# Rework of the expert-phase SBUF layout: staging of the last two experts' second weights, single gather operand buffers, double-buffered transposed rows, and the order of the hand-over from weight preparation to the expert loop

A Trainium2 kernel in raw Bass, reviewed for correctness before it was run.

## The reference

~~~python
import numpy as np
import jax
import jax.numpy as jnp
def _softmax(x, axis=-1):
    return jax.nn.softmax(x, axis=axis)
def _gelu(x):
    return jax.nn.gelu(x, approximate=True)
def _silu(x):
    return jax.nn.silu(x)
def _sigmoid(x):
    return jax.nn.sigmoid(x)
def _layernorm(x, axis=-1, eps=1e-05):
    m = jnp.mean(x, axis=axis, keepdims=True)
    v = jnp.var(x, axis=axis, keepdims=True)
    return (x - m) / jnp.sqrt(v + eps)
def _scatter_add(tgt, idx, src, axis=0):
    return tgt.at[idx].add(src)
def _segment_sum(src, seg, n):
    return jax.ops.segment_sum(src, seg, n)
kernel_name = 'mk_seq_preln_d1_jaxref_r4_332231'
def setup_inputs(seed: int=0):
    np.random.seed(seed)
    _w = jnp.asarray
    def _L0_attn_setup():
        import jax, jax.numpy as jnp
        import numpy as np
        B, S, QD = (2, 1024, 512)
        H, D = (32, 64)
        INNER = H * D
        key = jax.random.key(seed)
        ks = jax.random.split(key, 6)
        scale = 1.0 / np.sqrt(QD)
        return {'hidden_states': jax.random.normal(ks[0], (B, S, QD), dtype=jnp.float32), 'Wq': jax.random.normal(ks[1], (QD, INNER), dtype=jnp.float32) * scale, 'Wk': jax.random.normal(ks[2], (QD, INNER), dtype=jnp.float32) * scale, 'Wv': jax.random.normal(ks[3], (QD, INNER), dtype=jnp.float32) * scale, 'Wo': jax.random.normal(ks[4], (INNER, QD), dtype=jnp.float32) * (1.0 / np.sqrt(INNER)), 'bo': jax.random.normal(ks[5], (QD,), dtype=jnp.float32) * 0.01}
    _L0_attn_in = _L0_attn_setup()
    def _L0_ffn_setup():
        import jax, jax.numpy as jnp
        import numpy as np
        E, TOP_K, D, H = (8, 2, 512, 352)
        B, S = (2, 512)
        key = jax.random.key(seed)
        ks = jax.random.split(key, 8)
        x = jax.random.normal(ks[0], (B, S, D), dtype=jnp.float32)
        gate_w = jax.random.normal(ks[1], (E, D), dtype=jnp.float32) * (1.0 / np.sqrt(D))
        gate_b = jax.random.normal(ks[2], (E,), dtype=jnp.float32) * 0.01
        bias = jnp.zeros((E,), dtype=jnp.float32)
        w1 = jax.random.normal(ks[3], (E, H, D), dtype=jnp.float32) * (1.0 / np.sqrt(D))
        b1 = jax.random.normal(ks[4], (E, H), dtype=jnp.float32) * 0.01
        w2 = jax.random.normal(ks[5], (E, D, H), dtype=jnp.float32) * (1.0 / np.sqrt(H))
        b2 = jax.random.normal(ks[6], (E, D), dtype=jnp.float32) * 0.01
        return {'x': x, 'gate_w': gate_w, 'gate_b': gate_b, 'bias': bias, 'w1': w1, 'b1': b1, 'w2': w2, 'b2': b2}
    _L0_ffn_in = _L0_ffn_setup()
    _d = {'L0_attn_hidden_states': _L0_attn_in['hidden_states'], 'L0_attn_Wq': _L0_attn_in['Wq'], 'L0_attn_Wk': _L0_attn_in['Wk'], 'L0_attn_Wv': _L0_attn_in['Wv'], 'L0_attn_Wo': _L0_attn_in['Wo'], 'L0_attn_bo': _L0_attn_in['bo'], 'L0_ffn_gate_w': _L0_ffn_in['gate_w'], 'L0_ffn_gate_b': _L0_ffn_in['gate_b'], 'L0_ffn_bias': _L0_ffn_in['bias'], 'L0_ffn_w1': _L0_ffn_in['w1'], 'L0_ffn_b1': _L0_ffn_in['b1'], 'L0_ffn_w2': _L0_ffn_in['w2'], 'L0_ffn_b2': _L0_ffn_in['b2']}
    _x0 = _d['L0_attn_hidden_states']
    _d['L0_attn_hidden_states'] = jax.random.normal(jax.random.fold_in(jax.random.key(seed), 1), (1, 2048, 512), dtype=_x0.dtype)
    del _x0
    return _d
def reference(L0_attn_hidden_states, L0_attn_Wq, L0_attn_Wk, L0_attn_Wv, L0_attn_Wo, L0_attn_bo, L0_ffn_gate_w, L0_ffn_gate_b, L0_ffn_bias, L0_ffn_w1, L0_ffn_b1, L0_ffn_w2, L0_ffn_b2):
    def _L0_attn_ref(hidden_states, Wq, Wk, Wv, Wo, bo):
        import jax, jax.numpy as jnp
        import numpy as np
        B, S, QD = (2, 1024, 512)
        H, D = (32, 64)
        INNER = H * D
        b, s, _ = hidden_states.shape
        def proj(W):
            return (hidden_states @ W).reshape(b, s, H, D).transpose(0, 2, 1, 3)
        q = jax.nn.relu(proj(Wq))
        k = jax.nn.relu(proj(Wk))
        v = proj(Wv)
        kv = jnp.einsum('bhsd,bhse->bhde', k, v)
        qkv = jnp.einsum('bhsd,bhde->bhse', q, kv)
        key_sum = k.sum(axis=2)
        normalizer = jnp.einsum('bhsd,bhd->bhs', q, key_sum)
        normalizer = jnp.clip(normalizer, 1e-06, None)[..., None]
        out = qkv / normalizer
        out = out.transpose(0, 2, 1, 3).reshape(b, s, INNER)
        return out @ Wo + bo
    def _L0_ffn_ref(x, gate_w, gate_b, bias, w1, b1, w2, b2):
        import jax, jax.numpy as jnp
        import numpy as np
        E, TOP_K, D, H = (8, 2, 512, 352)
        B, S = (2, 512)
        b, s, d = x.shape
        xf = x.reshape(-1, d)
        scores = xf @ gate_w.T + gate_b + bias
        top_scores, top_idx = jax.lax.top_k(scores, TOP_K)
        gates = jax.nn.softmax(top_scores, axis=-1)
        comb = jnp.sum(jax.nn.one_hot(top_idx, E, dtype=gates.dtype) * gates[..., None], axis=1)
        h = jax.nn.silu(jnp.einsum('td,ehd->teh', xf, w1) + b1)
        y = jnp.einsum('teh,edh->ted', h, w2) + b2
        out = jnp.einsum('ted,te->td', y, comb)
        return out.reshape(b, s, d)
    x = L0_attn_hidden_states
    x = x + _L0_attn_ref(_layernorm(x, axis=-1), L0_attn_Wq, L0_attn_Wk, L0_attn_Wv, L0_attn_Wo, L0_attn_bo)
    x = x + _L0_ffn_ref(_layernorm(x, axis=-1), L0_ffn_gate_w, L0_ffn_gate_b, L0_ffn_bias, L0_ffn_w1, L0_ffn_b1, L0_ffn_w2, L0_ffn_b2)
    return x
_drawn_inputs = setup_inputs
def setup_inputs(seed=0):
    import zlib
    import numpy as np
    out = dict(_drawn_inputs(seed))
    spreads = {'L0_ffn_bias': (0.0, 0.1)}
    factors = {'L0_ffn_b1': 8.0, 'L0_ffn_b2': 8.0}
    for name, (base, spread) in spreads.items():
        noise = np.random.default_rng([zlib.crc32(name.encode()), seed]).standard_normal(out[name].shape)
        drawn = base * np.exp(spread * noise) if base else spread * noise
        out[name] = jnp.asarray(drawn.astype(out[name].dtype))
    for name, factor in factors.items():
        out[name] = (out[name] * factor).astype(out[name].dtype)
    return out
~~~

## The kernel before

This version passed the check below.

Parts that the change does not touch are left out, as marked.

~~~python
from contextlib import ExitStack
import concourse.bass as bass
from concourse import mybir
F32 = mybir.dt.float32
F32R = mybir.dt.float32r
BF16 = mybir.dt.bfloat16
F16 = mybir.dt.float16
I32 = mybir.dt.int32
U16 = mybir.dt.uint16
U32 = mybir.dt.uint32
ALU = mybir.AluOpType
ACT = mybir.ActivationFunctionType
AX_X = mybir.AxisListType.X
ds = bass.ds
P = 128
T = 2048
D = 512
INNER = 2048
HD = 64
NT = T // P
FB = D // P
CW = 512
NC = INNER // CW
CB = CW // P
HC = CW // HD
NP = INNER // P
E = 8
H = 352
EH = E * H
HB = 3
HR = H - 2 * P
W1T = EH // P
NS = T * 2 // P + E - 1
TW = NS + 1
EROWS = T // P + 1
MROWS = E * EROWS + 1
ZROWS = -(-MROWS // 10)
ZEROED = 10 * ZROWS
FAR = 1e30
EPS = 1e-5
KB = 1024
BASE = 16512
def block_kernel(nc, x, Wq, Wk, Wv, Wo, bo, gate_w, gate_b, gbias, w1, b1, w2, b2, out):
    xnT_dram = nc.dram_tensor("xnT_dram", (NT, P, D), F32, kind="Internal").ap()
    xr_dram = nc.dram_tensor("xr_dram", (ZEROED * P, 2 * D), U16, kind="Internal").ap()
    meta_dram = nc.dram_tensor("meta_dram", (MROWS * P, 2), F32, kind="Internal").ap()
# ... lines 47 to 76 left out
    WQ_HI, WQ_LO = (104, 112, 120, 96), (64, 72, 80, 88)
# ... lines 78 to 122 left out
    tile_expert = sb("tile_expert", TW, M0 + 7392, I32)
    b1T = sb("b1T", HB * E, M0 + 7552)
    b2T = sb("b2T", FB * E, M0 + 7712)
    zero = sb("zero", D, 198 * KB)
    zero16 = sb("zero16", D, 198 * KB + 512, U16)
    w1_hi = sb("w1_hi", FB * EH, 0, F32R)
    w1_lo = sb("w1_lo", FB * EH, 44 * KB, F32R)
    w2_hi = sb("w2_hi", E * HB * D, 88 * KB, F32R)
    w2_lo = sb("w2_lo", E * HB * D, 136 * KB, F32R)
    w1_at = [(n * KB) for n in (152, 154, 156, 158, 190, 192, *range(104, 122, 2), 134, 136, 194, 182, 184, 186, 188)]
    w1_in = [sb(f"w1_in{k}", D, w1_at[k]) for k in range(W1T)]
    W2C = H + 1
    W2M = 156 * KB - 128
    w2_at = [122 * KB, 122 * KB + 5664, W2M + 5664, W2M, W2M + 2 * 5664, W2M + 3 * 5664,
             184 * KB, 184 * KB + 5664]
    w2_in = [sb(f"w2_in{e}", FB * W2C, w2_at[e]) for e in range(E)]
    meta_src = sb("meta_src", 2 * P, M0 + 1024)
    meta_in = sb("meta_in", 2 * P, M0 + 3072)
    R2 = 196 * KB
    used = [R2]
    def small_sb(name, cols, dt=F32):
        at_ = used[0]
        used[0] += -(-(2 if dt is BF16 else 4) * cols // 32) * 32
        assert used[0] <= R2 + 4 * KB
# ... lines 147 to 168 left out
    AT_END = M0 + 4096
    padt = sb("padt", TW, AT_END)
    add_base = sb("add_base", NS, AT_END + 160)
    same = sb("same", NS, AT_END + 320)
    add_iota = sb("add_iota", TW, AT_END + 320, I32)
    n_e = small_sb("n_e", E)
    same2 = sb("same2", 2, AT_END + 480)
    add_after = sb("add_after", NS, M0 + 6656, I32)
    add_last = sb("add_last", 1, M0 + 6976, I32)
    far = sb("far", TW, M0 + 6816)
    gate_e = sb("gate_e", TW, M0 + 7840)
    gT_hi = [sb(f"gT_hi{b}", D, (184 + 4 * b) * KB, F32R) for b in range(2)]
    gT_lo = [sb(f"gT_lo{b}", D, (186 + 4 * b) * KB, F32R) for b in range(2)]
    gx = [sb(f"gx{b}", D, (186 + 4 * b) * KB) for b in range(2)]
    h_in = sb("h_in", H, 192 * KB)
    hT_hi = [sb("hT_hi0", HB * P, 192 * KB + 1408, F32R), sb("hT_hi1", HB * P, M0 + 5120, F32R)]
    hT_lo = [sb("hT_lo0", HB * P, 192 * KB + 2944, F32R), sb("hT_lo1", HB * P, 192 * KB + 4480, F32R)]
    xgT = sb("xgT", 2 * D, M0 + 1024, U16)
    y = [sb("y0", D, 198 * KB), sb("y1", D, M0 + 3072)]
    y_last = sb("y_last", D, 188 * KB)
    with ExitStack() as ctx:
        def pb(name, n=1):
            return ctx.enter_context(nc.psum_tensor(name, [P, n * 512], F32))
        def sem(name):
            return ctx.enter_context(nc.semaphore(name))
        pA = pb("pA", 4)
        pK = pb("pK", 2)
        pT = pb("pT", 1)
        pX = pb("pX", 1)
# ... lines 198 to 288 left out
        b2_put = sem("b2_put")
        w_put = sem("w_put")
        w_hi_ready = sem("w_hi_ready")
        w_lo_ready = sem("w_lo_ready")
        neg_ready = sem("neg_ready")
        w_sub_put = sem("w_sub_put")
        w_act_ready = sem("w_act_ready")
        meta_filled = sem("meta_filled")
# ... lines 297 to 306 left out
        up_to_ready = sem("up_to_ready")
        experts_ready = sem("experts_ready")
        after_ready = sem("after_ready")
        meta_put = sem("meta_put")
        ids_ready = sem("ids_ready")
        far_ready = sem("far_ready")
        tanh_ready = sem("tanh_ready")
        gates_ready = sem("gates_ready")
        hT_ones = sem("hT_ones")
        s_xt = sem("s_xt")
        rows_ready = sem("rows_ready")
        rec_lo = sem("rec_lo")
        rec_hi = sem("rec_hi")
        s_add = [sem(f"s_add{i}") for i in range(2)]
        gT_hi_ready = sem("gT_hi_ready")
        gT_lo_ready = sem("gT_lo_ready")
        h_put = sem("h_put")
        h_ready = sem("h_ready")
        hT_put = sem("hT_put")
# ... lines 326 to 331 left out
        WSTEPS = W1T + E * HB
        w_bank = lambda k: (pK, pK, pA, pA, pA, pA)[k % 6][:, (0, 1, 0, 1, 2, 3)[k % 6] * 512:((0, 1, 0, 1, 2, 3)[k % 6] + 1) * 512]
        PE_STEPS = [*range(4), 11, 15, 19, 22, 25, 31, 37]
        W1_SUBS = sum(k < W1T for k in PE_STEPS)
        DVE_STEPS = [k for k in range(WSTEPS) if k not in PE_STEPS]
        def w_step(k, w1_to, w2_to, bank):
            if k < W1T:
                return bank.rearrange("p (f n) -> p f n", f=FB), P, \
                    w1_to[:, :].rearrange("p (f n) -> p f n", f=FB)[:, :, k * P:(k + 1) * P]
            e, hb = divmod(k - W1T, HB)
            w = min(P, W2C - hb * P)
            at_ = (e * HB + hb) * D
            return bank[0:w], w, w2_to[0:w, at_:at_ + D]
        WK_SPLIT = ((2, 1), (3, 1), (4, 1), (5, 1), (8, 2), (9, 2), (10, 2), (11, 2), (13, 3), (14, 3), (15, 3), (15, 3))
        wk_blocks = lambda n: [(c, i % FB) for i, (m, c) in enumerate(WK_SPLIT) if m == n]
        WQ_SPLIT = ((2, 1), (2, 3), (3, 1), (3, 2))
        FIRST = ((0, 0), (0, 1), (1, 0), (1, 1), (0, 2), (1, 2), (0, 3), (1, 3))
# ... lines 349 to 364 left out
        def _(sp):
# ... lines 366 to 462 left out
            tile_io(NT - 2)
            def load_w2(e):
                sp.dma_start(w2_in[e][:, :].rearrange("p (f n) -> p f n", f=FB)[:, :, 0:H],
                             w2[e].rearrange("(f p) n -> p f n", p=P)).then_inc(s_w2[e], 16)
# ... lines 467 to 475 left out
            load_w1(15, 16, s_w1c)
            load_w2(0)
            load_w2(1)
            sp.wait_ge(dots_done, E * (NT - 2))
            load_w1(17, W1T, s_w1c)
            sp.wait_ge(o_put, NC * NT)
            load_w1(16, 17, s_w1c)
            sp.wait_ge(x2_ready, NT)
            load_w2(2)
            load_w2(4)
            sp.dma_start(out[(NT - 1) * P:NT * P, :], x2[:, :]).then_inc(x2_stored, 16)
            sp.wait_ge(w_sub_put, 4)
            load_w2(3)
            sp.wait_ge(xn2T_put, 2)
            sp.wait_ge(x2_stored, 16 * NT)
            sp.wait_ge(xp_ready, NT)
            load_w2(5)
            sp.wait_ge(w_put, W1T)
            sp.wait_ge(w_sub_put, W1_SUBS)
            for e in range(6, E):
                load_w2(e)
            def load_tile(i):
                if i >= 1:
                    sp.wait_ge(rec_lo, i)
                    sp.wait_ge(rec_hi, i)
                row = sp.value_load(meta_row[i:i + 1, 0:1], min_val=0, max_val=MROWS - 1)
                sp.dma_start_transpose(xgT[:, :].rearrange("p (c n) -> p c n", n=P),
                                       xr_dram[ds(row * P, P), :]).then_inc(s_xt, 16)
            sp.wait_ge(s_xr, 32 * (NT - 1))
            sp.wait_ge(s_xr_last, 32)
            sp.wait_ge(rows_ready, 1)
            for i in range(NS):
                load_tile(i)
            sp.wait_ge(s_add[0], 16 * (NS // 2 + 1))
            sp.wait_ge(s_add[1], 16 * (NS // 2))
            sp.wait_ge(x2_stored, 16 * NT)
            sp.wait_ge(dump_stored, 16)
        @block.gpsimd
        def _(pool):
            pool.memset(ident[:, :], 1.0).then_inc(pool_own, 1)
# ... lines 516 to 575 left out
            STEPS = 8
# ... lines 577 to 596 left out
            def put_rows(r, b):
# ... lines 598 to 600 left out
                for c in range(2):
                    pool.indirect_dma_start(xr_dram, bass.IndirectOffsetOnAxis(slot_i[b][:, c:c + 1].bitcast(U32), 0),
                                            rows[:, :], None).then_inc(s_xr_last if isinstance(r, int) and r == NT - 1 else s_xr, 16)
            def put_meta(b):
                for c in range(2):
                    pool.indirect_dma_start(meta_dram, bass.IndirectOffsetOnAxis(slot_i[b][:, c:c + 1].bitcast(U32), 0),
# ... lines 607 to 633 left out
            def add_out(i):
# ... lines 635 to 649 left out
                pool.indirect_dma_start(out, bass.IndirectOffsetOnAxis(slot_token[:, i:i + 1].bitcast(U32), 0),
                                        rows, None, bounds_check=T - 1, oob_is_err=False,
                                        compute_op=ALU.add).then_inc(s_add[i % 2], 16)
            def put_b2(e):
                pool.tensor_copy(w2_in[e][:, :].rearrange("p (f n) -> p f n", f=FB)[:, :, H:H + 1],
                                 b2T[:, e * FB:(e + 1) * FB].unsqueeze(2)).then_inc(b2_put, 1)
# ... lines 656 to 676 left out
            for e in range(2, 6):
                put_b2(e)
            pool.wait_ge(up_to_ready, 1)
            pool.tensor_scalar(past, up_to, iota_p[:, :], None, ALU.is_le)
            tab(pool.tensor_scalar(spare, tiles_of, -1.0, float(EROWS), ALU.mult, ALU.add))
            row8 = small[:, 4 * E:5 * E].unsqueeze(1)
            tab(pool.tensor_tensor(row8, past.unsqueeze(1), spare.unsqueeze(1), ALU.mult))
            fold(row8, E)
            tab(pool.tensor_tensor(row8[:, :, 0:1], row8[:, :, 0:1], iota_p[:, :].unsqueeze(1), ALU.add))
            pool.tensor_scalar(meta_row[:, :].unsqueeze(1), row8[:, :, 0:1], float(MROWS - 1), None, ALU.min).then_inc(rows_ready, 1)
            for b in range(2):
                put_meta(b)
            tab(pool.tensor_tensor(by8(cmp[:, :]), wide(iota_j[:, :], E), many(up_to, TW), ALU.subtract))
            tab(pool.tensor_scalar(by8(cmp[:, :]), by8(cmp[:, :]), 0.0, None, ALU.is_ge))
            fold(by8(cmp[:, :]), E)
            tab(pool.tensor_copy(padt[:, :].unsqueeze(2), by8(cmp[:, :])[:, :, 0:1]))
            pool.tensor_scalar(tile_expert[:, :], padt[:, :], float(E - 1), None, ALU.min).then_inc(experts_ready, 1)
            pool.wait_ge(w_put, W1T)
            pool.wait_ge(w_sub_put, W1_SUBS)
            put_b2(6)
            put_b2(7)
            pool.wait_ge(rows_ready, 1)
            for b in range(2):
                pool.wait_ge(s_meta[b], 16 * NT)
            pool.indirect_dma_start(meta_in[:, :], None, meta_rows, bass.IndirectOffsetOnAxis(meta_row[:, :].bitcast(U32), 0)
                                    ).then_inc(s_metain, 16)
            pool.wait_ge(experts_ready, 1)
            tab(pool.iota(add_iota[:, :], pattern=[[16, TW // 2], [0, 2]], base=16, channel_multiplier=0))
            tab(pool.tensor_copy(add_base[:, :], add_iota[:, 0:NS]))
            tab(pool.tensor_tensor(same[:, :], padt[:, 1:TW], padt[:, 0:NS], ALU.subtract))
# ... lines 707 to 725 left out
        def _(act):
            def split_wk(c, b):
# ... lines 728 to 731 left out
                at_ = (c * FB + b) * CW
                nc.scalar.copy(wk_hi[:, at_:at_ + CW], wk_in[:, b * CW:(b + 1) * CW]).then_inc(wk_hi_ready, 1)
            def sqrt_var(t):
                act.wait_ge(var_ready, t + 1)
                nc.scalar.activation(rs[:, 0:1], mv[:, 1:2], ACT.Sqrt, bias=eps[:, :]).then_inc(sqrt_ready, 1)
            def put_xnT(t):
                act.wait_ge(xnT_put, t + 1)
                nc.scalar.copy(xnT[:, ds(t * D, D)], pT[:, :]).then_inc(xnT_ready, 1)
            def split_xnT(n, t, b):
                if isinstance(n, int) and n < 2:
                    act.wait_ge(xnT_ready, n + 1)
                else:
                    act.wait_ge(kproj_done, n - 1)
                    act.nop(nofuse=True)
                nc.scalar.copy(xnT_hi[:, b * D:(b + 1) * D], xnT[:, ds(t * D, D)]).then_inc(xnT_hi_ready, 1)
            def split_xn(n, t, b):
                if not (isinstance(n, int) and n < 2):
                    act.wait_ge(a_done, n - 1)
                nc.scalar.copy(xn_hi[:, b * D:(b + 1) * D], xn[:, ds(t * D, D)]).then_inc(xn_hi_ready, 1)
            def split_k(n, b):
                act.wait_ge(kproj_done, n + 1)
# ... lines 753 to 766 left out
            act.wait_ge(xnT_put, 1)
            nc.scalar.copy(xnT_hi[:, 0:D], pT[:, :]).then_inc(xnT_hi_ready, 1)
            split_wk(0, 2)
            act.wait_ge(xnT_lo_ready, 1)
# ... lines 771 to 782 left out
            nc.scalar.copy(gwT[:, :], pX[:, 96:128])
            nc.scalar.copy(b2T[:, :], pX[:, 64:96]).then_inc(bT_ready, 1)
            for n in range(NT):
                if n > 0:
# ... lines 787 to 799 left out
            def act_operands(n, b, loads):
                act.wait_ge(s_wv[b], loads)
                nc.scalar.copy(wv_hi[:, b * D:(b + 1) * D], wv_in[:, b * D:(b + 1) * D])
                nc.scalar.copy(wo_hi[:, b * D:(b + 1) * D], wo_in[:, b * D:(b + 1) * D]).then_inc(operands_hi, 1)
            def act_pair(n, j):
                nc.scalar.copy(blocks(at_hl)[:, :, 0:P], blocks(at)[:, :, j * P:(j + 1) * P])
                nc.scalar.copy(ks_hl[:, 0:P], kacc[:, ds(n * P, P)]).then_inc(c_hi_ready, 1)
            def act_part(n):
                act.wait_ge(kv_put, n + 1)
                nc.scalar.copy(part[:, :].rearrange("p (a n) -> p a n", a=2), halves(pT)[:, :, P:2 * P]).then_inc(part_ready, 1)
            def act_bd(n):
                act.wait_ge(kv_ready, n + 1)
# ... lines 812 to 818 left out
            def act_m(n):
                act.wait_ge(m_put, n + 1)
                nc.scalar.copy(m_hi[:, ds(n * D, D)], m_bank(n)).then_inc(m_hi_ready, 1)
            def at_ready(c):
                act.wait_ge(kacc_done, c * NT)
# ... lines 824 to 846 left out
            def half_wq(c, h):
                act.wait_ge(s_wq[c], 16)
                s = slice(h * 2 * CW, (h + 1) * 2 * CW)
                nc.scalar.copy(wq_hi[c][:, s], wk_in[:, s]).then_inc(wq_hi_ready, 1)
            with act.Fori(1, NC - 1) as c:
                at_ready(c)
# ... lines 853 to 872 left out
            def act_qsT(m, b):
                act.wait_ge(qsT_put, m + 1)
                if not (isinstance(m, int) and m < 2):
                    act.wait_ge(o_put, m - 1)
                nc.scalar.copy(qsT_hi[:, b * CW:(b + 1) * CW], pA[:, (2 + b) * 512:(3 + b) * 512]).then_inc(qsT_hi_ready, 1)
            def act_qx(t, b):
                act.wait_ge(q_put, 7 if isinstance(t, int) and t == 2 else 4 * t - 4)
                act.wait_ge(s_xnTin, 16 * t - 16)
                nc.scalar.copy(xnT_hi[:, b * D:(b + 1) * D], xnT_in[:, :]).then_inc(xnT_hi_ready, 1)
            def pair_hi(n):
                act_pair(n, n % 4)
# ... lines 884 to 888 left out
            N = NP - 4
# ... lines 890 to 936 left out
            def put_xn2T(t):
                act.wait_ge(xn2T_put, t + 1)
                act.wait_ge(meta_filled, 32)
                nc.scalar.copy(xn2T[:, :], pT[:, :]).then_inc(xn2T_ready, 1)
            def put_planes(t):
                act.wait_ge(xn2_ready, t + 1)
                if isinstance(t, int) and t == NT - 2:
                    act.wait_ge(dots_done, E * t)
                elif not (isinstance(t, int) and t == 0):
                    act.wait_ge(s_xr, 32 * t)
                to = xp_last if isinstance(t, int) and t == NT - 2 else xp
                nc.scalar.copy(planes(to), words(xn2[:, :])).then_inc(xp_ready, 1)
            def act_unit(m, c):
                act_q(m, c % 2)
# ... lines 951 to 998 left out
            put_planes(NT - 2)
            def w_hi(k):
                act.wait_ge(w_put, k + 1)
                src, rows, dst = w_step(k, w1_hi, w2_hi, w_bank(k))
                nc.scalar.copy(dst, src).then_inc(w_hi_ready, 1)
            def w_act_lo(k):
                act.wait_ge(w_sub_put, PE_STEPS.index(k) + 1)
                src, rows, dst = w_step(k, w1_lo, w2_lo, w_bank(k))
                nc.scalar.copy(dst, src).then_inc(w_act_ready, 1)
            act.wait_ge(o_put, NC * NT)
            for k in range(3):
                w_hi(k)
            sqrt_var(2 * NT - 1)
            nc.scalar.activation(warm[:, :], eps[:, :], ACT.Silu)
            w_hi(3)
            w_act_lo(0)
            w_act_lo(1)
            w_hi(4)
            w_act_lo(2)
            put_xn2T(1)
            w_hi(5)
            w_act_lo(3)
            for k in range(6, 43):
                w_hi(k)
                if k - 2 in PE_STEPS:
                    w_act_lo(k - 2)
            def act_rec(i, b):
                act.wait_ge(s_xt, 16 * i + 16)
                if isinstance(i, int) and i < 2:
                    act.wait_ge(w_put, WSTEPS if i else WSTEPS - HB)
                else:
                    act.wait_ge(h_put, i - 1)
                nc.scalar.copy(words(gx[b][:, :])[:, 0, :], planes(xgT)[:, 0, :]).then_inc(rec_lo, 1)
            def act_gT(i, b):
                act.wait_ge(rec_hi, i + 1)
                act.wait_ge(rec_lo, i + 1)
                nc.scalar.copy(gT_hi[b][:, :], gx[b][:, :]).then_inc(gT_hi_ready, 1)
            def act_h(i, b):
                act.wait_ge(h_put, i + 1)
                if not (isinstance(i, int) and i == 0):
                    act.wait_ge(hT_put, i)
                nc.scalar.copy(h_in[:, :], h_bank[b]).then_inc(h_ready, 1)
            def act_silu(i):
                e = act.value_load(tile_expert[0:1, ds(i, 1)], min_val=0, max_val=E - 1)
                act.wait_ge(hT_put, i + 1)
                if not (isinstance(i, int) and i == 0):
                    act.wait_ge(hT_lo_ready, i)
                for n in range(HB):
                    w = min(P, H - n * P)
                    last = nc.scalar.activation(hT[0:w, n * P:(n + 1) * P], pX[0:w, n * P:(n + 1) * P], ACT.Silu,
                                                bias=b1T[0:w, ds(n * E + e, 1)])
                last.then_inc(hT_ready, 1)
            def act_expert(i, b):
                act_h(i, b)
                if not isinstance(i, int) or i + 2 < NS:
                    act_rec(i + 2, b)
                    act_gT(i + 2, b)
                act_silu(i)
            w_hi(43)
            act_rec(0, 0)
            act_gT(0, 0)
            w_hi(44)
            w_hi(45)
            act_rec(1, 1)
            act_gT(1, 1)
            act.wait_ge(experts_ready, 1)
            act.wait_ge(hT_ones, 2)
            act_expert(0, 0)
            act.wait_ge(far_ready, 1)
            nc.scalar.activation(gate_e[:, :], far[:, :], ACT.Tanh, scale=0.5).then_inc(tanh_ready, 1)
            act_expert(1, 1)
            with act.Fori(1, (NS - 3) // 2) as h:
                for b in range(2):
                    act_expert(2 * h + b, b)
# ... lines 1073 to 1075 left out
        def _(dve):
# ... lines 1077 to 1096 left out
            def normalize1(t):
                newton_rstd(t)
                normalize(xn[:, ds(t * D, D)], xn[:, ds(t * D, D)]).then_inc(xn_ready, 1)
            def lo(dst, src, hi):
                return nc.vector.tensor_tensor(dst, src, f(hi), ALU.subtract)
            def split_wk(c, b):
                dve.wait_ge(wk_hi_ready, c * FB + b + 1)
                at_ = (c * FB + b) * CW
                lo(wk_lo[:, at_:at_ + CW], wk_in[:, b * CW:(b + 1) * CW], wk_hi[:, at_:at_ + CW]).then_inc(wk_lo_ready, 1)
            def split_xnT(n, t, b):
                dve.wait_ge(xnT_hi_ready, n + 1)
                s = slice(b * D, (b + 1) * D)
                lo(xnT_lo[:, s], xnT[:, ds(t * D, D)], xnT_hi[:, s]).then_inc(xnT_lo_ready, 1)
            def split_xn(n, t, b):
                dve.wait_ge(xn_hi_ready, n + 1)
                s = slice(b * D, (b + 1) * D)
                lo(xn_lo[:, s], xn[:, ds(t * D, D)], xn_hi[:, s]).then_inc(xn_lo_ready, 1)
            def split_k(n, b):
                dve.wait_ge(k_hi_ready, n + 1)
# ... lines 1116 to 1136 left out
            dve.wait_ge(xnT_hi_ready, 1)
            lo(xnT_lo[:, 0:D], pT[:, :], xnT_hi[:, 0:D]).then_inc(xnT_lo_ready, 1)
            split_wk(0, 2)
            dve.wait_ge(s_second, 16)
# ... lines 1141 to 1163 left out
            def dve_pair(n, j, b):
# ... lines 1165 to 1169 left out
                nc.vector.tensor_tensor(blocks(at_hl)[:, :, P:2 * P], blocks(at)[:, :, j * P:(j + 1) * P],
                                        f(blocks(at_hl)[:, :, 0:P]), ALU.subtract)
                lo(ks_hl[:, P:2 * P], kacc[:, ds(n * P, P)], ks_hl[:, 0:P]).then_inc(c_lo_ready, 1)
            def dve_kvT(n):
                dve.wait_ge(part_ready, n + 1)
# ... lines 1175 to 1187 left out
            def dve_m(n):
                dve.wait_ge(m_hi_ready, n + 1)
                lo(m_lo[:, ds(n * D, D)], m_bank(n), m_hi[:, ds(n * D, D)]).then_inc(m_lo_ready, 1)
            def half_wq(c, h):
                dve.wait_ge(wq_hi_ready, 2 * c + h + 1)
                s = slice(h * 2 * CW, (h + 1) * 2 * CW)
                lo(wq_lo[c][:, s], wk_in[:, s], wq_hi[c][:, s]).then_inc(wq_lo_ready, 1)
            def dve_chunk(c):
                for j in range(4):
# ... lines 1197 to 1229 left out
            def dve_qsT(m, b):
                dve.wait_ge(qsT_hi_ready, m + 1)
                s = slice(b * CW, (b + 1) * CW)
                lo(qsT_lo[:, s], pA[:, (2 + b) * 512:(3 + b) * 512], qsT_hi[:, s]).then_inc(qsT_lo_ready, 1)
            def dve_qx(t, b):
                dve.wait_ge(xnT_hi_ready, t + (NC * NT + 1))
                s = slice(b * D, (b + 1) * D)
                lo(xnT_lo[:, s], xnT_in[:, :], xnT_hi[:, s]).then_inc(xnT_lo_ready, 1)
            def residual(t):
                dve.wait_ge(o_put, 7 if isinstance(t, int) and t == 0 else 4 * t + 4)
# ... lines 1240 to 1284 left out
            N = NP - 4
# ... lines 1286 to 1390 left out
            x2_stats(NT - 1)
            layernorm2(NT - 1)
            dve.wait_ge(xn2_ready, NT)
            dve.wait_ge(s_xr, 32 * (NT - 2))
            nc.vector.tensor_copy(planes(xp), words(xn2[:, :])).then_inc(xp_ready, 1)
            def w_lo(k):
                dve.wait_ge(w_hi_ready, k + 1)
                if k == 32:
                    dve.wait_ge(w_sub_put, PE_STEPS.index(31) + 1)
                src, rows, dst = w_step(k, w1_lo, w2_lo, w_bank(k))
                hi = w_step(k, w1_hi, w2_hi, w_bank(k))[2]
                nc.vector.tensor_tensor(dst, src, f(hi), ALU.subtract).then_inc(w_lo_ready, 1)
            v = nc.vector
            lo_steps = lambda a, b: [w_lo(k) for k in range(a, b) if k in DVE_STEPS]
            def tiles_per_expert():
                c16 = cmp[:, 0:E * NT].rearrange("p (e k) -> p e k", e=E)
                c8 = by8(cmp[:, 0:E * E])
                v.tensor_copy(n_e[:, :], pT[:, E:2 * E]).then_inc(tiles_step, 1)
                dve.wait_ge(tiles_step, 1)
# ... lines 1410 to 1413 left out
                v.tensor_tensor(c8, by8(tri8[:, :]), many(tiles_of, E), ALU.mult).then_inc(tiles_step, 1)
                dve.wait_ge(tiles_step, 4)
                v.tensor_reduce(up_to, c8, AX_X, ALU.add).then_inc(up_to_ready, 1)
            put_slot8(NT - 2, 0)
            lo_steps(0, 6)
            put_scores(NT - 1)
            lo_steps(6, 11)
            put_slot8(NT - 1, 1)
            tiles_per_expert()
            lo_steps(11, 43)
            def hT_fill():
                v.memset(hT[96:128, 2 * P:3 * P], 0.0).then_inc(hT_ones, 1)
                dve.wait_ge(hT_ones, 1)
                v.memset(hT[96:97, 2 * P:3 * P], 1.0).then_inc(hT_ones, 1)
            def put_gates():
                dve.wait_ge(tanh_ready, 1)
                v.tensor_scalar(slot_gate[:, :], gate_e[:, :], -0.5, 0.5, ALU.mult, ALU.add).then_inc(gates_ready, 1)
            def dve_rec(i, b):
                dve.wait_ge(s_xt, 16 * i + 16)
                if isinstance(i, int) and i < 2:
                    dve.wait_ge(w_put, WSTEPS if i else WSTEPS - HB)
                else:
                    dve.wait_ge(h_put, i - 1)
                v.tensor_copy(words(gx[b][:, :])[:, 1, :], planes(xgT)[:, 1, :]).then_inc(rec_hi, 1)
            def dve_gT(i, b):
                dve.wait_ge(gT_hi_ready, i + 1)
                lo(gT_lo[b][:, :], gx[b][:, :], gT_hi[b][:, :]).then_inc(gT_lo_ready, 1)
            def dve_hT(i, b):
                dve.wait_ge(hT_ready, i + 1)
                if not (isinstance(i, int) and i < 2):
                    dve.wait_ge(y_put, i - 1)
                v.tensor_copy(hT_hi[b][:, :], hT).then_inc(hT_hi_ready, 1)
                dve.wait_ge(hT_hi_ready, i + 1)
                lo(hT_lo[b][:, :], hT, hT_hi[b][:, :]).then_inc(hT_lo_ready, 1)
            def dve_y(i, b, added):
                dve.wait_ge(y_put, i + 1)
                if not (isinstance(i, int) and i < 2):
                    dve.wait_ge(s_add[b], added)
                v.tensor_scalar(y[b][:, :], y_bank[b], slot_gate[:, ds(i, 1)], None, ALU.mult).then_inc(y_ready, 1)
            dve_rec(0, 0)
            w_lo(43)
            dve_gT(0, 0)
            w_lo(44)
            dve_rec(1, 1)
            w_lo(45)
            dve_gT(1, 1)
            hT_fill()
            dve.wait_ge(meta_put, 1)
            v.tensor_copy(slot_token[:, :], pX[:, 0:TW]).then_inc(ids_ready, 1)
            v.tensor_copy(far[:, :], pX[:, TW:2 * TW]).then_inc(far_ready, 1)
            dve.wait_ge(after_ready, 1)
            for i in range(2):
                dve_rec(i + 2, i)
                dve_gT(i + 2, i)
                dve_hT(i, i)
            put_gates()
            dve.wait_ge(gates_ready, 1)
            for i in range(2, 4):
                dve_rec(i + 2, i - 2)
                dve_gT(i + 2, i - 2)
                dve_y(i - 2, i - 2, 0)
                dve_hT(i, i - 2)
            with dve.Fori(2, (NS - 3) // 2) as h:
                for b in range(2):
                    dve_rec(2 * h + (b + 2), b)
                    dve_gT(2 * h + (b + 2), b)
                    dve_y(2 * h + (b - 2), b, 16 * h - 16)
                    dve_hT(2 * h + b, b)
            for i in range(NS - 3, NS):
                if i + 2 < NS:
                    dve_rec(i + 2, i % 2)
                    dve_gT(i + 2, i % 2)
                dve_y(i - 2, i % 2, 16 * ((i - 2) // 2))
                dve_hT(i, i % 2)
            dve_y(NS - 2, 1, 16 * ((NS - 2) // 2))
            dve.wait_ge(y_put, NS)
            v.tensor_scalar(y_last[:, :], y_bank[0], slot_gate[:, NS - 1:NS], None, ALU.mult).then_inc(y_ready, 1)
        @block.tensor
        def _(pe):
            def three(dst, lhs, rhs, start, stop):
                nc.tensor.matmul(dst, lhs[0], rhs[0], start=start, stop=False)
                nc.tensor.matmul(dst, lhs[0], rhs[1], start=False, stop=False)
                return nc.tensor.matmul(dst, lhs[1], rhs[0], start=False, stop=stop)
            def two(pair, at, n):
                return (pair[0][:, at:at + n] if isinstance(at, int) else pair[0][:, ds(at, n)],
                        pair[1][:, at:at + n] if isinstance(at, int) else pair[1][:, ds(at, n)])
            pe.wait_ge(ident_ready, 1)
            def transpose_xn(t, b):
                pe.wait_ge(xn_ready, t + 1)
                if not (isinstance(t, int) and t == 0):
                    pe.wait_ge(xnT_ready, t)
                for i in range(FB):
                    last = nc.tensor.transpose(pT[:, i * P:(i + 1) * P], xn[:, t * D + i * P:t * D + (i + 1) * P], ident[:, :])
                last.then_inc(xnT_put, 1)
            def project_k(n, c, b):
                pe.wait_ge(xnT_lo_ready, n + 1)
                if not (isinstance(n, int) and n < 2):
                    pe.wait_ge(kacc_done, n - 1)
                for i in range(FB):
# ... lines 1513 to 1565 left out
            def pe_m(n, b):
# ... lines 1567 to 1569 left out
                pe.wait_ge(kv_lo_ready, n + 1)
                three(m_bank(n), (bd_hi[:, :], bd_lo[:, :]), two((wo_hi, wo_lo), b * D, D), True, True).then_inc(m_put, 1)
            def pe_chunk(c):
                n0 = c * NT
# ... lines 1574 to 1642 left out
            N = NP - 4
# ... lines 1644 to 1734 left out
            def w_transpose(k):
# ... lines 1736 to 1748 left out
                if k >= W1T and (k - W1T) % HB == 0:
                    e = (k - W1T) // HB
                    pe.wait_ge(s_w2[e], 16)
                    pe.wait_ge(b2_put, e + 1)
                raw(k, True).then_inc(w_put, 1)
            def subtract_hi(k):
                pe.wait_ge(w_hi_ready, k + 1)
                raw(k, False)
                dst, rows, hi = w_step(k, w1_hi, w2_hi, w_bank(k))
                nc.tensor.matmul(dst, neg_ident[0:rows, 0:rows], hi, start=False, stop=True).then_inc(w_sub_put, 1)
            w_transpose(0)
            w_transpose(1)
# ... lines 1761 to 1784 left out
            def meta_transpose():
# ... lines 1786 to 1788 left out
                nc.tensor.transpose(pX[:, TW:2 * TW], m[:, :, 1], ident[0:TW, 0:TW]).then_inc(meta_put, 1)
            for k in range(16, WSTEPS - 2):
                w_transpose(k)
                if k - 2 in PE_STEPS:
                    subtract_hi(k - 2)
            def pe_h(i, b, e):
                pe.wait_ge(gT_lo_ready, i + 1)
                if isinstance(i, int) and i < 2:
                    pe.wait_ge(w_lo_ready, DVE_STEPS.index(44 if i else 42) + 1)
                else:
                    pe.wait_ge(h_ready, i - 1)
                for n in range(FB):
                    last = three(h_bank[b], two((gT_hi[b], gT_lo[b]), n * P, P), two((w1_hi, w1_lo), e * H + n * EH, H),
                                 n == 0, n == FB - 1)
                last.then_inc(h_put, 1)
            def pe_hT(i):
                pe.wait_ge(h_ready, i + 1)
                if isinstance(i, int) and i == 0:
                    pe.wait_ge(far_ready, 1)
                else:
                    pe.wait_ge(hT_ready, i)
                for n in range(HB):
                    w = min(P, H - n * P)
                    last = nc.tensor.transpose(pX[0:w, n * P:(n + 1) * P], h_in[:, n * P:n * P + w], ident[:, :])
                last.then_inc(hT_put, 1)
            def pe_y(i, b, e):
# ... lines 1815 to 1818 left out
                else:
                    pe.wait_ge(y_ready, i - 1)
                for n in range(HB):
                    w = min(P, W2C - n * P)
                    hs = (hT_hi[b][0:w, n * P:(n + 1) * P], hT_lo[b][0:w, n * P:(n + 1) * P])
                    at_ = e * (HB * D) + n * D
                    last = three(y_bank[b], hs, (w2_hi[0:w, ds(at_, D)], w2_lo[0:w, ds(at_, D)]),
                                 n == 0, n == HB - 1)
                last.then_inc(y_put, 1)
            def expert(i):
                return pe.value_load(tile_expert[0:1, ds(i, 1)], min_val=0, max_val=E - 1)
            for k in range(WSTEPS - 2, WSTEPS):
                w_transpose(k)
            pe.wait_ge(experts_ready, 1)
            pe_h(0, 0, expert(0))
            meta_transpose()
            pe_h(1, 1, expert(1))
            pe_hT(0)
            pe_hT(1)
            for i in range(2, 4):
                pe_h(i, i % 2, expert(i))
                pe_y(i - 2, i % 2, expert(i - 2))
                pe_hT(i)
            with pe.Fori(2, NS // 2) as h:
                for b in range(2):
                    i = 2 * h + b
                    pe_h(i, b, expert(i))
                    pe_y(2 * h + (b - 2), b, expert(2 * h + (b - 2)))
                    pe_hT(i)
            pe_h(NS - 1, 0, expert(NS - 1))
            pe_y(NS - 3, 0, expert(NS - 3))
            pe_hT(NS - 1)
            pe_y(NS - 2, 1, expert(NS - 2))
            pe_y(NS - 1, 0, expert(NS - 1))
_NAMES = ["attn_hidden_states", "attn_Wq", "attn_Wk", "attn_Wv", "attn_Wo", "attn_bo",
          "ffn_gate_w", "ffn_gate_b", "ffn_bias", "ffn_w1", "ffn_b1", "ffn_w2", "ffn_b2"]
def kernel(**inputs):
# ... lines 1856 to 1860 left out
    for name in _NAMES:
# ... lines 1862 to 1865 left out
        args.append(nc.dram_tensor(f"in_{name}", a.shape, F32, kind="ExternalInput").ap())
    args.append(nc.dram_tensor("out", (T + P, D), F32, kind="ExternalOutput").ap())
# ... lines 1868 to 1871 left out
~~~

## The change

The change lets the first expert tile start before weight preparation ends. `xgT` becomes two buffers with one semaphore each, so the transposing load of the next tile overlaps work on the current one. `gx`, `gT_hi` and `gT_lo` become single buffers placed clear of the last `w2_in` staging areas. `w2_in[6]` and `w2_in[7]` move down, with `w2_in[7]` sharing space with the tail of `w2_lo`, and waits on `w_put`, `s_xr` and `gT_lo_ready` order the reuse.

~~~diff
--- before.py
+++ after.py
@@ -131,11 +131,11 @@
     w2_lo = sb("w2_lo", E * HB * D, 136 * KB, F32R)
     w1_at = [(n * KB) for n in (152, 154, 156, 158, 190, 192, *range(104, 122, 2), 134, 136, 194, 182, 184, 186, 188)]
     w1_in = [sb(f"w1_in{k}", D, w1_at[k]) for k in range(W1T)]
     W2C = H + 1
-    W2M = 156 * KB - 128
+    W2M = 156 * KB - 192
     w2_at = [122 * KB, 122 * KB + 5664, W2M + 5664, W2M, W2M + 2 * 5664, W2M + 3 * 5664,
-             184 * KB, 184 * KB + 5664]
+             W2M + 5 * 5664, W2M + 4 * 5664]
     w2_in = [sb(f"w2_in{e}", FB * W2C, w2_at[e]) for e in range(E)]
     meta_src = sb("meta_src", 2 * P, M0 + 1024)
     meta_in = sb("meta_in", 2 * P, M0 + 3072)
     R2 = 196 * KB
@@ -176,17 +176,17 @@
     add_after = sb("add_after", NS, M0 + 6656, I32)
     add_last = sb("add_last", 1, M0 + 6976, I32)
     far = sb("far", TW, M0 + 6816)
     gate_e = sb("gate_e", TW, M0 + 7840)
-    gT_hi = [sb(f"gT_hi{b}", D, (184 + 4 * b) * KB, F32R) for b in range(2)]
-    gT_lo = [sb(f"gT_lo{b}", D, (186 + 4 * b) * KB, F32R) for b in range(2)]
-    gx = [sb(f"gx{b}", D, (186 + 4 * b) * KB) for b in range(2)]
-    h_in = sb("h_in", H, 192 * KB)
-    hT_hi = [sb("hT_hi0", HB * P, 192 * KB + 1408, F32R), sb("hT_hi1", HB * P, M0 + 5120, F32R)]
-    hT_lo = [sb("hT_lo0", HB * P, 192 * KB + 2944, F32R), sb("hT_lo1", HB * P, 192 * KB + 4480, F32R)]
-    xgT = sb("xgT", 2 * D, M0 + 1024, U16)
+    h_in = sb("h_in", H, 186 * KB)
+    hT_hi = [sb("hT_hi0", HB * P, 186 * KB + 1408, F32R), sb("hT_hi1", HB * P, M0 + 5120, F32R)]
+    gx = sb("gx", D, 189 * KB)
+    gT_hi = sb("gT_hi", D, 191 * KB, F32R)
+    gT_lo = sb("gT_lo", D, 193 * KB, F32R)
+    hT_lo = [sb("hT_lo0", HB * P, 195 * KB, F32R), sb("hT_lo1", HB * P, 195 * KB + 1536, F32R)]
+    xgT = [sb("xgT0", 2 * D, M0 + 1024, U16), sb("xgT1", 2 * D, 184 * KB, U16)]
     y = [sb("y0", D, 198 * KB), sb("y1", D, M0 + 3072)]
-    y_last = sb("y_last", D, 188 * KB)
+    y_last = sb("y_last", D, 189 * KB)
     with ExitStack() as ctx:
         def pb(name, n=1):
             return ctx.enter_context(nc.psum_tensor(name, [P, n * 512], F32))
         def sem(name):
@@ -312,9 +312,9 @@
         far_ready = sem("far_ready")
         tanh_ready = sem("tanh_ready")
         gates_ready = sem("gates_ready")
         hT_ones = sem("hT_ones")
-        s_xt = sem("s_xt")
+        s_xt = [sem(f"s_xt{b}") for b in range(2)]
         rows_ready = sem("rows_ready")
         rec_lo = sem("rec_lo")
         rec_hi = sem("rec_hi")
         s_add = [sem(f"s_add{i}") for i in range(2)]
@@ -491,20 +491,23 @@
             sp.wait_ge(xp_ready, NT)
             load_w2(5)
             sp.wait_ge(w_put, W1T)
             sp.wait_ge(w_sub_put, W1_SUBS)
-            for e in range(6, E):
-                load_w2(e)
+            load_w2(6)
             def load_tile(i):
-                if i >= 1:
-                    sp.wait_ge(rec_lo, i)
-                    sp.wait_ge(rec_hi, i)
+                if i == 0:
+                    sp.wait_ge(rows_ready, 1)
+                elif i == 1:
+                    sp.wait_ge(w_put, WSTEPS - HB)
+                else:
+                    sp.wait_ge(rec_lo, i - 1)
+                    sp.wait_ge(rec_hi, i - 1)
                 row = sp.value_load(meta_row[i:i + 1, 0:1], min_val=0, max_val=MROWS - 1)
-                sp.dma_start_transpose(xgT[:, :].rearrange("p (c n) -> p c n", n=P),
-                                       xr_dram[ds(row * P, P), :]).then_inc(s_xt, 16)
+                sp.dma_start_transpose(xgT[i % 2][:, :].rearrange("p (c n) -> p c n", n=P),
+                                       xr_dram[ds(row * P, P), :]).then_inc(s_xt[i % 2], 16)
             sp.wait_ge(s_xr, 32 * (NT - 1))
             sp.wait_ge(s_xr_last, 32)
-            sp.wait_ge(rows_ready, 1)
+            load_w2(7)
             for i in range(NS):
                 load_tile(i)
             sp.wait_ge(s_add[0], 16 * (NS // 2 + 1))
             sp.wait_ge(s_add[1], 16 * (NS // 2))
@@ -683,19 +686,21 @@
             tab(pool.tensor_tensor(row8, past.unsqueeze(1), spare.unsqueeze(1), ALU.mult))
             fold(row8, E)
             tab(pool.tensor_tensor(row8[:, :, 0:1], row8[:, :, 0:1], iota_p[:, :].unsqueeze(1), ALU.add))
             pool.tensor_scalar(meta_row[:, :].unsqueeze(1), row8[:, :, 0:1], float(MROWS - 1), None, ALU.min).then_inc(rows_ready, 1)
-            for b in range(2):
-                put_meta(b)
+            pool.wait_ge(w_put, W1T)
+            pool.wait_ge(w_sub_put, W1_SUBS)
+            put_b2(6)
+            pool.wait_ge(s_xr, 32 * (NT - 1))
+            pool.wait_ge(s_xr_last, 32)
+            put_b2(7)
             tab(pool.tensor_tensor(by8(cmp[:, :]), wide(iota_j[:, :], E), many(up_to, TW), ALU.subtract))
             tab(pool.tensor_scalar(by8(cmp[:, :]), by8(cmp[:, :]), 0.0, None, ALU.is_ge))
             fold(by8(cmp[:, :]), E)
             tab(pool.tensor_copy(padt[:, :].unsqueeze(2), by8(cmp[:, :])[:, :, 0:1]))
             pool.tensor_scalar(tile_expert[:, :], padt[:, :], float(E - 1), None, ALU.min).then_inc(experts_ready, 1)
-            pool.wait_ge(w_put, W1T)
-            pool.wait_ge(w_sub_put, W1_SUBS)
-            put_b2(6)
-            put_b2(7)
+            for b in range(2):
+                put_meta(b)
             pool.wait_ge(rows_ready, 1)
             for b in range(2):
                 pool.wait_ge(s_meta[b], 16 * NT)
             pool.indirect_dma_start(meta_in[:, :], None, meta_rows, bass.IndirectOffsetOnAxis(meta_row[:, :].bitcast(U32), 0)
@@ -1017,26 +1022,31 @@
             w_act_lo(2)
             put_xn2T(1)
             w_hi(5)
             w_act_lo(3)
-            for k in range(6, 43):
+            for k in range(6, 41):
                 w_hi(k)
                 if k - 2 in PE_STEPS:
                     w_act_lo(k - 2)
             def act_rec(i, b):
-                act.wait_ge(s_xt, 16 * i + 16)
-                if isinstance(i, int) and i < 2:
-                    act.wait_ge(w_put, WSTEPS if i else WSTEPS - HB)
+                act.wait_ge(s_xt[b], 16 * (i // 2) + 16 if isinstance(i, int) else 8 * i + (16 - 8 * b))
+                if isinstance(i, int) and i == 0:
+                    act.wait_ge(w_put, W1T)
+                    act.wait_ge(w_sub_put, W1_SUBS)
                 else:
-                    act.wait_ge(h_put, i - 1)
-                nc.scalar.copy(words(gx[b][:, :])[:, 0, :], planes(xgT)[:, 0, :]).then_inc(rec_lo, 1)
-            def act_gT(i, b):
+                    act.wait_ge(gT_lo_ready, i)
+                nc.scalar.copy(words(gx[:, :])[:, 0, :], planes(xgT[b])[:, 0, :]).then_inc(rec_lo, 1)
+            def act_gT(i):
                 act.wait_ge(rec_hi, i + 1)
                 act.wait_ge(rec_lo, i + 1)
-                nc.scalar.copy(gT_hi[b][:, :], gx[b][:, :]).then_inc(gT_hi_ready, 1)
+                if not (isinstance(i, int) and i == 0):
+                    act.wait_ge(h_put, i)
+                nc.scalar.copy(gT_hi[:, :], gx[:, :]).then_inc(gT_hi_ready, 1)
             def act_h(i, b):
                 act.wait_ge(h_put, i + 1)
-                if not (isinstance(i, int) and i == 0):
+                if isinstance(i, int) and i == 0:
+                    act.wait_ge(w_put, WSTEPS - HB)
+                else:
                     act.wait_ge(hT_put, i)
                 nc.scalar.copy(h_in[:, :], h_bank[b]).then_inc(h_ready, 1)
             def act_silu(i):
                 e = act.value_load(tile_expert[0:1, ds(i, 1)], min_val=0, max_val=E - 1)
@@ -1048,20 +1058,20 @@
                     last = nc.scalar.activation(hT[0:w, n * P:(n + 1) * P], pX[0:w, n * P:(n + 1) * P], ACT.Silu,
                                                 bias=b1T[0:w, ds(n * E + e, 1)])
                 last.then_inc(hT_ready, 1)
             def act_expert(i, b):
+                if not isinstance(i, int) or i + 1 < NS:
+                    act_gT(i + 1)
                 act_h(i, b)
                 if not isinstance(i, int) or i + 2 < NS:
                     act_rec(i + 2, b)
-                    act_gT(i + 2, b)
                 act_silu(i)
-            w_hi(43)
             act_rec(0, 0)
-            act_gT(0, 0)
-            w_hi(44)
-            w_hi(45)
+            w_hi(41)
+            act_gT(0)
+            for k in range(42, WSTEPS):
+                w_hi(k)
             act_rec(1, 1)
-            act_gT(1, 1)
             act.wait_ge(experts_ready, 1)
             act.wait_ge(hT_ones, 2)
             act_expert(0, 0)
             act.wait_ge(far_ready, 1)
@@ -1396,8 +1406,10 @@
             def w_lo(k):
                 dve.wait_ge(w_hi_ready, k + 1)
                 if k == 32:
                     dve.wait_ge(w_sub_put, PE_STEPS.index(31) + 1)
+                if k == WSTEPS - HB:
+                    dve.wait_ge(w_put, WSTEPS)
                 src, rows, dst = w_step(k, w1_lo, w2_lo, w_bank(k))
                 hi = w_step(k, w1_hi, w2_hi, w_bank(k))[2]
                 nc.vector.tensor_tensor(dst, src, f(hi), ALU.subtract).then_inc(w_lo_ready, 1)
             v = nc.vector
@@ -1419,26 +1431,27 @@
             put_scores(NT - 1)
             lo_steps(6, 11)
             put_slot8(NT - 1, 1)
             tiles_per_expert()
-            lo_steps(11, 43)
+            lo_steps(11, 41)
             def hT_fill():
                 v.memset(hT[96:128, 2 * P:3 * P], 0.0).then_inc(hT_ones, 1)
                 dve.wait_ge(hT_ones, 1)
                 v.memset(hT[96:97, 2 * P:3 * P], 1.0).then_inc(hT_ones, 1)
             def put_gates():
                 dve.wait_ge(tanh_ready, 1)
                 v.tensor_scalar(slot_gate[:, :], gate_e[:, :], -0.5, 0.5, ALU.mult, ALU.add).then_inc(gates_ready, 1)
             def dve_rec(i, b):
-                dve.wait_ge(s_xt, 16 * i + 16)
-                if isinstance(i, int) and i < 2:
-                    dve.wait_ge(w_put, WSTEPS if i else WSTEPS - HB)
+                dve.wait_ge(s_xt[b], 16 * (i // 2) + 16 if isinstance(i, int) else 8 * i + (16 - 8 * b))
+                if isinstance(i, int) and i == 0:
+                    dve.wait_ge(w_put, W1T)
+                    dve.wait_ge(w_sub_put, W1_SUBS)
                 else:
-                    dve.wait_ge(h_put, i - 1)
-                v.tensor_copy(words(gx[b][:, :])[:, 1, :], planes(xgT)[:, 1, :]).then_inc(rec_hi, 1)
-            def dve_gT(i, b):
+                    dve.wait_ge(gT_lo_ready, i)
+                v.tensor_copy(words(gx[:, :])[:, 1, :], planes(xgT[b])[:, 1, :]).then_inc(rec_hi, 1)
+            def dve_gT(i):
                 dve.wait_ge(gT_hi_ready, i + 1)
-                lo(gT_lo[b][:, :], gx[b][:, :], gT_hi[b][:, :]).then_inc(gT_lo_ready, 1)
+                lo(gT_lo[:, :], gx[:, :], gT_hi[:, :]).then_inc(gT_lo_ready, 1)
             def dve_hT(i, b):
                 dve.wait_ge(hT_ready, i + 1)
                 if not (isinstance(i, int) and i < 2):
                     dve.wait_ge(y_put, i - 1)
@@ -1450,40 +1463,40 @@
                 if not (isinstance(i, int) and i < 2):
                     dve.wait_ge(s_add[b], added)
                 v.tensor_scalar(y[b][:, :], y_bank[b], slot_gate[:, ds(i, 1)], None, ALU.mult).then_inc(y_ready, 1)
             dve_rec(0, 0)
-            w_lo(43)
-            dve_gT(0, 0)
-            w_lo(44)
+            w_lo(41)
+            dve_gT(0)
+            for k in range(42, WSTEPS):
+                w_lo(k)
             dve_rec(1, 1)
-            w_lo(45)
-            dve_gT(1, 1)
             hT_fill()
             dve.wait_ge(meta_put, 1)
             v.tensor_copy(slot_token[:, :], pX[:, 0:TW]).then_inc(ids_ready, 1)
             v.tensor_copy(far[:, :], pX[:, TW:2 * TW]).then_inc(far_ready, 1)
             dve.wait_ge(after_ready, 1)
             for i in range(2):
+                dve_gT(i + 1)
                 dve_rec(i + 2, i)
-                dve_gT(i + 2, i)
                 dve_hT(i, i)
             put_gates()
             dve.wait_ge(gates_ready, 1)
             for i in range(2, 4):
+                dve_gT(i + 1)
                 dve_rec(i + 2, i - 2)
-                dve_gT(i + 2, i - 2)
                 dve_y(i - 2, i - 2, 0)
                 dve_hT(i, i - 2)
             with dve.Fori(2, (NS - 3) // 2) as h:
                 for b in range(2):
+                    dve_gT(2 * h + (b + 1))
                     dve_rec(2 * h + (b + 2), b)
-                    dve_gT(2 * h + (b + 2), b)
                     dve_y(2 * h + (b - 2), b, 16 * h - 16)
                     dve_hT(2 * h + b, b)
             for i in range(NS - 3, NS):
+                if i + 1 < NS:
+                    dve_gT(i + 1)
                 if i + 2 < NS:
                     dve_rec(i + 2, i % 2)
-                    dve_gT(i + 2, i % 2)
                 dve_y(i - 2, i % 2, 16 * ((i - 2) // 2))
                 dve_hT(i, i % 2)
             dve_y(NS - 2, 1, 16 * ((NS - 2) // 2))
             dve.wait_ge(y_put, NS)
@@ -1797,9 +1810,9 @@
                     pe.wait_ge(w_lo_ready, DVE_STEPS.index(44 if i else 42) + 1)
                 else:
                     pe.wait_ge(h_ready, i - 1)
                 for n in range(FB):
-                    last = three(h_bank[b], two((gT_hi[b], gT_lo[b]), n * P, P), two((w1_hi, w1_lo), e * H + n * EH, H),
+                    last = three(h_bank[b], two((gT_hi, gT_lo), n * P, P), two((w1_hi, w1_lo), e * H + n * EH, H),
                                  n == 0, n == FB - 1)
                 last.then_inc(h_put, 1)
             def pe_hT(i):
                 pe.wait_ge(h_ready, i + 1)
@@ -1831,10 +1844,10 @@
                 w_transpose(k)
             pe.wait_ge(experts_ready, 1)
             pe_h(0, 0, expert(0))
             meta_transpose()
+            pe_hT(0)
             pe_h(1, 1, expert(1))
-            pe_hT(0)
             pe_hT(1)
             for i in range(2, 4):
                 pe_h(i, i % 2, expert(i))
                 pe_y(i - 2, i % 2, expert(i - 2))
~~~

## The check

The check is the build for the chip, then a run in the instruction-level simulator with its race detector on. The run must end, and the outputs must be finite and agree with the reference within bounds. The ways it can end:

A. it passes
B. a data race: two accesses to the same memory (SBUF, PSUM or DRAM) that nothing orders, a PSUM bank conflict among them
C. a semaphore race: a wait that different increments can meet, or an increment or clear that is not ordered with a wait and can change what the wait sees
D. deadlock or hang: instructions wait on each other for ever, whether the build finds the cycle, the simulator stops, or the run times out
E. NaN or inf turns up in an output or on the way
F. wrong values: finite, but they differ from the reference by more than the check allows
G. a read of memory that was never written or still holds another tile's data, or an access out of bounds
H. the build refuses the kernel: no space, an operand or instruction that the hardware rules do not allow, or a check of the builder such as low-precision accumulation
I. the chip stops the program with an error

## The review, before the run

Offsets below are relative to the `sb` base. `WSTEPS` is 46, `W1T` 22, `W1_SUBS` 7, `NS` 39.

**Staging against `w2_lo` (highest risk).**
- `w2_lo` spans 139264..188416. Step k writes 2048-byte slot k-22.
- `W2M = 156 * KB - 192` is 159552, and each staging tile holds 5648 bytes at a pitch of 5664.
- Experts 3, 2, 4 and 5 start at relative bytes 20288, 25952, 31616 and 37280, and expert 5 ends at 42928. Slot 9 is step 31, a PE step, and `k == 32` waits for its subtraction. Slots 12 to 17 belong to steps after the last read. Slot 18 (step 40) needs `w_put` 41, which PE reaches after `subtract_hi(37)`. These are safe.
- Expert 6 sits at 187872..193520. It touches only slot 23 and ends 16 bytes below `gx` at 193536. Safe.
- Expert 7 starts at `W2M + 4 * 5664` = 182208. Slot 20 covers 180224..182272, so the first 64 bytes of `w2_in[7]` are the last 64 bytes of slot 20. With the old 128 the start would have been exactly 182272.

Slot 20 is step 42 (expert 6, hb 2). `w_lo(42)` writes partitions 0..96 there. `w_transpose(43)` reads `w2_in[7]` columns 0..127 of f = 0, which include those 16 words, and `load_w2(7)` writes them.

The new guard is `if k == WSTEPS - HB: dve.wait_ge(w_put, WSTEPS)`, which is k = 43, one step too late. `w_lo(42)` waits only for `w_hi_ready` 43, and that implies only `w_put` 43, meaning steps 0..42.

Earlier DVE waits do not help. `dve_rec(0, 0)` needs `s_xt[0]`, `w_put` 22 and `w_sub_put` 7. `dve_gT(0)` needs `gT_hi_ready` 1. None implies `w_put` 44. Issuing `load_w2(7)` before tile 0 on SP does not order PE's step 43 read before `w_lo(42)` either.

In the other direction, step 43 reuses the bank of step 37, so nothing visible makes PE wait for `w_lo(42)`. PE can run ahead over six banks, so the values may well come out right, but the accesses are unordered.

**Other buffers.**
- `xgT[1]` (184 KB) and `h_in` (186 KB) lie on `w2_in[6]`. Both wait for `w_put` 43, after its last read. `hT_hi0` follows `h_in` by data flow.
- `gx`, `gT_hi` and `gT_lo` (189..195 KB) lie on old `w1_in` tiles. `w_put` 22 and `w_sub_put` 7 cover them.
- `gx` reuse: both `rec` copies wait for `gT_lo_ready` i, after both reads of tile i-1.
- `gT_hi` reuse: `act_gT` waits for `h_put` i, and `gT_lo` follows through `gT_hi_ready`.
- `y_last` on `gx`: `y_put` `NS` follows the last `gT_lo` use.
- `hT_lo1` now reaches 198 KB, 128 bytes further into the small-tile area. Those tiles appear dead by then, though some definitions are not shown.

**Counts.**
- `8 * i + (16 - 8 * b)` with i = 2m+b gives 16m+16, matching `s_xt[b]`.
- `load_tile(i)` waits for `rec` i-1, which frees the buffer of tile i-2.
- `rec` and `gT` each run 39 times: ACT runs 0, 1, 2..35 and the tail, and DVE matches.

**Deadlock.**
- `w_lo(43)` waits for step 45, whose bank needs step 39, already done.
- Moving `pe_hT(0)` before `pe_h(1)` closes no cycle: it waits for `h_ready` 1 and `far_ready` 1, and neither needs `pe_h(1)`. The steady cycle `pe_h(i)`, `act_gT(i+1)`, `act_h(i)`, `dve_gT(i+1)`, `act_rec(i+2)`, `pe_hT(i)` closes with no cycle.
- Pool waits for `s_xr` after `rows_ready`; its row scatters come earlier.

**Engine rules and numerics.** The transposing loads stay on the SP queue. The arithmetic is unchanged.

The least trusted place is the start of `w2_in[7]` against `w_lo(42)`.

Chances: A 9%, B 79%, C 1%, D 3%, E 1%, F 4%, G 2%, H 1%, I 0%.
Forecast: B

## The result

The version failed with a data race.

~~~text
RaceCondition: Single-core race (core 0)
WRITE(w2_lo_134) without proper synchronization with prior op READ(w2_in7_164) which is PE instruction #3906, but this WRITE is only synchronized with PE instructions through #3905.
Prior Instruction I-9224 :  PE Matmult wait:S[b2_put]>=8 out=[dt.float32@pK_set+512:[[1024, 128], [1, 128]]] in=[dt.float32@ident_98_set:[[128, 128], [1, 128]], dt.float32@w2_in7_164_set:[[1412, 128], [1, 128]]] start_tensor_calc=True stop_tensor_calc=False is_transpose=True tile_size=(128, 128) tile_position=(0, 0) 
Current Instruction I-6104 : DVE TensorTensor wait:S[w_hi_ready]>=43 out=[dt.float32r@w2_lo_134_set+10240:[[12288, 97], [1, 512]]] in=[dt.float32@pK_set:[[1024, 97], [1, 512]], dt.float32@w2_hi_133_set+10240:[[12288, 97], [1, 512]]] op=AluOpType.subtract  update:S[w_lo_ready]++1
~~~

## The repair

A later version passed the same check. Against the failing version:

~~~diff
--- before.py
+++ after.py
@@ -1401,19 +1401,19 @@
             x2_stats(NT - 1)
             layernorm2(NT - 1)
             dve.wait_ge(xn2_ready, NT)
             dve.wait_ge(s_xr, 32 * (NT - 2))
             nc.vector.tensor_copy(planes(xp), words(xn2[:, :])).then_inc(xp_ready, 1)
             def w_lo(k):
                 dve.wait_ge(w_hi_ready, k + 1)
                 if k == 32:
                     dve.wait_ge(w_sub_put, PE_STEPS.index(31) + 1)
-                if k == WSTEPS - HB:
+                if k == WSTEPS - HB - 1:
                     dve.wait_ge(w_put, WSTEPS)
                 src, rows, dst = w_step(k, w1_lo, w2_lo, w_bank(k))
                 hi = w_step(k, w1_hi, w2_hi, w_bank(k))[2]
                 nc.vector.tensor_tensor(dst, src, f(hi), ALU.subtract).then_inc(w_lo_ready, 1)
             v = nc.vector
             lo_steps = lambda a, b: [w_lo(k) for k in range(a, b) if k in DVE_STEPS]
             def tiles_per_expert():
                 c16 = cmp[:, 0:E * NT].rearrange("p (e k) -> p e k", e=E)
                 c8 = by8(cmp[:, 0:E * E])
~~~

## Why

**The overlap.** Offsets are relative to the `sb` base.
- `w2_lo` starts at 136 KB = 139264, and step k writes the 2048-byte slot k - 22.
- Step 42 (expert 6, hb 2) therefore writes 180224..182272.
- `w2_in[7]` now starts at `W2M + 4 * 5664`. With `W2M = 156 * KB - 192` = 159552 that is 182208.
- The two share 64 bytes. They are the last 16 columns of slot 20 and the first 16 columns of f = 0 in `w2_in[7]`, on the 97 partitions that `w_lo(42)` writes.

**Matching the message.**
- The DVE write has offset 10240 = 20 × 512 in `w2_lo`, reads `pK` at offset 0 (42 % 6 = 0) and waits for `w_hi_ready>=43`. It is `w_lo(42)`.
- The PE read takes 128 columns from the start of `w2_in7`, writes `pK` at +512 (43 % 6 = 1) and waits for `b2_put>=8`, which is `e + 1` for expert 7. It is the f = 0 transpose of step 43.

**The missing order.**
- ACT's `w_hi(42)` waits for `w_put` 43, which covers steps 0 to 42, and then raises `w_hi_ready` to 43.
- Through that chain DVE knows PE only to the end of step 42. This fits "only synchronized with PE instructions through #3905", with #3906 in step 43.
- The guard that should cover the reuse is `if k == WSTEPS - HB: dve.wait_ge(w_put, WSTEPS)`. `WSTEPS - HB` is 43, and `w_lo(42)` is issued just before it.
- The guard fits a `w2_in[7]` that begins at slot 21, that is at 182272. The 192 in `W2M` puts it 64 bytes lower.

`load_w2(7)` writes those 64 bytes too. The tool stopped at the PE read, so no separate report on the load is shown.

**The repair.**
- It changes one line: the wait on `w_put` 46 moves to `k == WSTEPS - HB - 1`, which is 42. The count of 46 comes only after steps 43 to 45, so every read of `w2_in[7]` is finished.
- Step 43 itself waits for `s_w2[7]`, so the load is ordered before `w_lo(42)` too.
- `w_lo(43)` to `w_lo(45)` follow `w_lo(42)` in DVE program order and stay behind the same wait.
- This is a real ordering and cures the race.
- It makes no cycle: steps 43 to 45 use the banks of steps 37 to 39, none of which needs `w_lo(42)`. The passing run confirms that it ends.

**Moving the addresses instead (not run).** `W2M = 156 * KB - 128` would put `w2_in[7]` exactly at 182272. But `w2_in[6]`, at `W2M + 5 * 5664`, would then end at 193584, 48 bytes past the start of `gx` at 193536. At this pitch an earlier guard is the smaller step.

**Not part of the fault.** The two `xgT` buffers and their semaphores, the single `gx`, `gT_hi` and `gT_lo`, the new waits in `load_tile`, the moved `put_meta` and the new place of `pe_hT(0)` are all unchanged in the version that passes.

**Not settled.** Whether the outputs of the failing run would have been wrong is not shown. The tool names the PE read as the prior operation, so in that run the read came before the write.

## On a chip

It can do harm on a chip. A `w_lo(42)` that lands between the load and the transpose replaces 16 columns of expert 7's staged weights. The engines run in parallel and meet only through semaphores (the Trainium skill's architecture overview), but which order a chip would take is not shown, and with PE ahead the values come out right.

## The review in hindsight

The review was right in cause and letter. The deciding step was turning each staging tile and each `w2_lo` slot into bytes and finding that `w2_in[7]` at 182208 starts 64 bytes before the end of slot 20, at 182272. It then set that beside the guard, "k = 43, one step too late", and followed `w_hi_ready` 43 back to `w_put` 43, which stops at step 42.

The tool names exactly that pair: the step 43 transpose of `w2_in7`, and the DVE subtraction that waits for `w_hi_ready>=43`. The review also closed the other orderings DVE might have inherited, from `dve_rec(0, 0)` and `dve_gT(0)`. It kept wrong values low because PE may run ahead, and the message agrees in placing the read first. No real flaw shows in the step that decided it.

## What to carry to other kernels

When a staging buffer is laid over the tail of a buffer that is still being filled, work out both ranges in bytes and find the first step whose write touches the overlap; the guard belongs no later than that step, on each engine that writes the overlap. A small shift of a base address to clear one neighbour can push the other end under the previous slot, so recheck both ends and every guard written as a step number. For that step, follow its wait back to the last producer instruction it implies, and ask whether the read it must follow lies within that.
